# Re-splitting the pair rows of the CIN stage into new groups, with the linear term carried by a constant row and the group-1 PSUM banks handled per quad

A Trainium2 kernel in raw Bass, reviewed for correctness before it was run.

## The reference

~~~python
import numpy as np
import jax
import jax.numpy as jnp
def _softmax(x, axis=-1):
    return jax.nn.softmax(x, axis=axis)
def _gelu(x):
    return jax.nn.gelu(x, approximate=True)
def _silu(x):
    return jax.nn.silu(x)
def _sigmoid(x):
    return jax.nn.sigmoid(x)
def _layernorm(x, axis=-1, eps=1e-05):
    m = jnp.mean(x, axis=axis, keepdims=True)
    v = jnp.var(x, axis=axis, keepdims=True)
    return (x - m) / jnp.sqrt(v + eps)
def _scatter_add(tgt, idx, src, axis=0):
    return tgt.at[idx].add(src)
def _segment_sum(src, seg, n):
    return jax.ops.segment_sum(src, seg, n)
kernel_name = 'mk_dlrm_tower_d1_rec_r8_c4f279'
def setup_inputs(seed: int=0):
    np.random.seed(seed)
    _w = jnp.asarray
    def _rec_inputs():
        import jax
        import jax.numpy as jnp
        _tk = jax.random.key(seed)
        dense_ctx = jax.random.normal(jax.random.fold_in(_tk, 190), (1024, 16), jnp.float32)
        ids = jnp.stack([jax.random.randint(jax.random.fold_in(_tk, 200 + f), (1024,), 0, v, jnp.int32) for f, v in enumerate([1000, 12500, 1250, 1000, 125000, 1250, 1000, 1250, 1000, 1250, 12500, 1000, 1250, 12500, 125000, 12500, 12500, 12500, 12500, 1250, 125000, 1250, 1000, 12500, 1000, 1000])], axis=1)
        tbl_0 = 0.05 * jax.random.normal(jax.random.fold_in(_tk, 500 + 0), (1000, 32), jnp.float32)
        tbl_1 = 0.05 * jax.random.normal(jax.random.fold_in(_tk, 500 + 1), (12500, 32), jnp.float32)
        tbl_2 = 0.05 * jax.random.normal(jax.random.fold_in(_tk, 500 + 2), (1250, 32), jnp.float32)
        tbl_3 = 0.05 * jax.random.normal(jax.random.fold_in(_tk, 500 + 3), (1000, 32), jnp.float32)
        tbl_4 = 0.05 * jax.random.normal(jax.random.fold_in(_tk, 500 + 4), (125000, 32), jnp.float32)
        tbl_5 = 0.05 * jax.random.normal(jax.random.fold_in(_tk, 500 + 5), (1250, 32), jnp.float32)
        tbl_6 = 0.05 * jax.random.normal(jax.random.fold_in(_tk, 500 + 6), (1000, 32), jnp.float32)
        tbl_7 = 0.05 * jax.random.normal(jax.random.fold_in(_tk, 500 + 7), (1250, 32), jnp.float32)
        tbl_8 = 0.05 * jax.random.normal(jax.random.fold_in(_tk, 500 + 8), (1000, 32), jnp.float32)
        tbl_9 = 0.05 * jax.random.normal(jax.random.fold_in(_tk, 500 + 9), (1250, 32), jnp.float32)
        tbl_10 = 0.05 * jax.random.normal(jax.random.fold_in(_tk, 500 + 10), (12500, 32), jnp.float32)
        tbl_11 = 0.05 * jax.random.normal(jax.random.fold_in(_tk, 500 + 11), (1000, 32), jnp.float32)
        tbl_12 = 0.05 * jax.random.normal(jax.random.fold_in(_tk, 500 + 12), (1250, 32), jnp.float32)
        tbl_13 = 0.05 * jax.random.normal(jax.random.fold_in(_tk, 500 + 13), (12500, 32), jnp.float32)
        tbl_14 = 0.05 * jax.random.normal(jax.random.fold_in(_tk, 500 + 14), (125000, 32), jnp.float32)
        tbl_15 = 0.05 * jax.random.normal(jax.random.fold_in(_tk, 500 + 15), (12500, 32), jnp.float32)
        tbl_16 = 0.05 * jax.random.normal(jax.random.fold_in(_tk, 500 + 16), (12500, 32), jnp.float32)
        tbl_17 = 0.05 * jax.random.normal(jax.random.fold_in(_tk, 500 + 17), (12500, 32), jnp.float32)
        tbl_18 = 0.05 * jax.random.normal(jax.random.fold_in(_tk, 500 + 18), (12500, 32), jnp.float32)
        tbl_19 = 0.05 * jax.random.normal(jax.random.fold_in(_tk, 500 + 19), (1250, 32), jnp.float32)
        tbl_20 = 0.05 * jax.random.normal(jax.random.fold_in(_tk, 500 + 20), (125000, 32), jnp.float32)
        tbl_21 = 0.05 * jax.random.normal(jax.random.fold_in(_tk, 500 + 21), (1250, 32), jnp.float32)
        tbl_22 = 0.05 * jax.random.normal(jax.random.fold_in(_tk, 500 + 22), (1000, 32), jnp.float32)
        tbl_23 = 0.05 * jax.random.normal(jax.random.fold_in(_tk, 500 + 23), (12500, 32), jnp.float32)
        tbl_24 = 0.05 * jax.random.normal(jax.random.fold_in(_tk, 500 + 24), (1000, 32), jnp.float32)
        tbl_25 = 0.05 * jax.random.normal(jax.random.fold_in(_tk, 500 + 25), (1000, 32), jnp.float32)
        _rk = jax.random.fold_in(_tk, 7)
        W_top1 = 0.0606339 * jax.random.normal(jax.random.fold_in(_tk, 801), (272, 512), jnp.float32)
        W_top2 = 0.0441942 * jax.random.normal(jax.random.fold_in(_tk, 802), (512, 256), jnp.float32)
        W_top3 = 0.0625 * jax.random.normal(jax.random.fold_in(_tk, 803), (256, 1), jnp.float32)
        b_top1 = jnp.zeros((512,), jnp.float32)
        b_top2 = jnp.zeros((256,), jnp.float32)
        return (dense_ctx, ids, tbl_0, tbl_1, tbl_2, tbl_3, tbl_4, tbl_5, tbl_6, tbl_7, tbl_8, tbl_9, tbl_10, tbl_11, tbl_12, tbl_13, tbl_14, tbl_15, tbl_16, tbl_17, tbl_18, tbl_19, tbl_20, tbl_21, tbl_22, tbl_23, tbl_24, tbl_25, W_top1, b_top1, W_top2, b_top2, W_top3)
    dense_ctx, ids, tbl_0, tbl_1, tbl_2, tbl_3, tbl_4, tbl_5, tbl_6, tbl_7, tbl_8, tbl_9, tbl_10, tbl_11, tbl_12, tbl_13, tbl_14, tbl_15, tbl_16, tbl_17, tbl_18, tbl_19, tbl_20, tbl_21, tbl_22, tbl_23, tbl_24, tbl_25, W_top1, b_top1, W_top2, b_top2, W_top3 = _rec_inputs()
    def _L0_rec_setup():
        import jax, jax.numpy as jnp
        import numpy as np
        M_FIELDS = 26
        H1 = 128
        H2 = 128
        BATCH = 256
        EMB_K = 32
        def _cin_layer(x_prev, x0, W, b):
            return jnp.einsum('bik,bjk,hij->bhk', x_prev, x0, W) + b[None, :, None]
        key = jax.random.key(seed)
        k0, k1, k2, k3, k4 = jax.random.split(key, 5)
        inputs = jax.random.normal(k0, (BATCH, M_FIELDS, EMB_K), dtype=jnp.float32)
        W1 = jax.random.normal(k1, (H1, M_FIELDS, M_FIELDS), dtype=jnp.float32) * 0.05
        b1 = jax.random.normal(k2, (H1,), dtype=jnp.float32) * 0.05
        W2 = jax.random.normal(k3, (H2, H1, M_FIELDS), dtype=jnp.float32) * 0.05
        b2 = jax.random.normal(k4, (H2,), dtype=jnp.float32) * 0.05
        return {'inputs': inputs, 'W1': W1, 'b1': b1, 'W2': W2, 'b2': b2}
    _L0_rec_all = _L0_rec_setup()
    _L0_rec_in = {k: v for k, v in _L0_rec_all.items() if k in ('W1', 'b1', 'W2', 'b2')}
    del _L0_rec_all
    return {'dense_ctx': dense_ctx, 'ids': ids, 'tbl_0': tbl_0, 'tbl_1': tbl_1, 'tbl_2': tbl_2, 'tbl_3': tbl_3, 'tbl_4': tbl_4, 'tbl_5': tbl_5, 'tbl_6': tbl_6, 'tbl_7': tbl_7, 'tbl_8': tbl_8, 'tbl_9': tbl_9, 'tbl_10': tbl_10, 'tbl_11': tbl_11, 'tbl_12': tbl_12, 'tbl_13': tbl_13, 'tbl_14': tbl_14, 'tbl_15': tbl_15, 'tbl_16': tbl_16, 'tbl_17': tbl_17, 'tbl_18': tbl_18, 'tbl_19': tbl_19, 'tbl_20': tbl_20, 'tbl_21': tbl_21, 'tbl_22': tbl_22, 'tbl_23': tbl_23, 'tbl_24': tbl_24, 'tbl_25': tbl_25, 'W_top1': W_top1, 'b_top1': b_top1, 'W_top2': W_top2, 'b_top2': b_top2, 'W_top3': W_top3, 'L0_rec_W1': _L0_rec_in['W1'], 'L0_rec_b1': _L0_rec_in['b1'], 'L0_rec_W2': _L0_rec_in['W2'], 'L0_rec_b2': _L0_rec_in['b2']}
def reference(dense_ctx, ids, tbl_0, tbl_1, tbl_2, tbl_3, tbl_4, tbl_5, tbl_6, tbl_7, tbl_8, tbl_9, tbl_10, tbl_11, tbl_12, tbl_13, tbl_14, tbl_15, tbl_16, tbl_17, tbl_18, tbl_19, tbl_20, tbl_21, tbl_22, tbl_23, tbl_24, tbl_25, W_top1, b_top1, W_top2, b_top2, W_top3, L0_rec_W1, L0_rec_b1, L0_rec_W2, L0_rec_b2):
    import jax
    import jax.numpy as jnp
    def _L0_rec_ref(inputs, W1, b1, W2, b2):
        import jax, jax.numpy as jnp
        import numpy as np
        M_FIELDS = 26
        H1 = 128
        H2 = 128
        BATCH = 256
        EMB_K = 32
        def _cin_layer(x_prev, x0, W, b):
            return jnp.einsum('bik,bjk,hij->bhk', x_prev, x0, W) + b[None, :, None]
        x1 = _cin_layer(inputs, inputs, W1, b1)
        x2 = _cin_layer(x1, inputs, W2, b2)
        res = jnp.concatenate([x1, x2], axis=1)
        return jnp.sum(res, axis=-1)
    e = jnp.stack([tbl_0[ids[:, 0]], tbl_1[ids[:, 1]], tbl_2[ids[:, 2]], tbl_3[ids[:, 3]], tbl_4[ids[:, 4]], tbl_5[ids[:, 5]], tbl_6[ids[:, 6]], tbl_7[ids[:, 7]], tbl_8[ids[:, 8]], tbl_9[ids[:, 9]], tbl_10[ids[:, 10]], tbl_11[ids[:, 11]], tbl_12[ids[:, 12]], tbl_13[ids[:, 13]], tbl_14[ids[:, 14]], tbl_15[ids[:, 15]], tbl_16[ids[:, 16]], tbl_17[ids[:, 17]], tbl_18[ids[:, 18]], tbl_19[ids[:, 19]], tbl_20[ids[:, 20]], tbl_21[ids[:, 21]], tbl_22[ids[:, 22]], tbl_23[ids[:, 23]], tbl_24[ids[:, 24]], tbl_25[ids[:, 25]]], axis=1)
    z = _L0_rec_ref(e, L0_rec_W1, L0_rec_b1, L0_rec_W2, L0_rec_b2)
    z = z.reshape(z.shape[0], -1)
    h = jnp.concatenate([z, dense_ctx], axis=1)
    h = jnp.maximum(h @ W_top1 + b_top1, 0.0)
    h = jnp.maximum(h @ W_top2 + b_top2, 0.0)
    y = h @ W_top3
    return y
_drawn_inputs = setup_inputs
def setup_inputs(seed=0):
    import zlib
    import numpy as np
    out = dict(_drawn_inputs(seed))
    spreads = {'b_top1': (0.0, 2.0), 'b_top2': (0.0, 0.8)}
    factors = {'tbl_0': 8.0,
     'tbl_1': 8.0,
     'tbl_2': 8.0,
     'tbl_3': 8.0,
     'tbl_4': 8.0,
     'tbl_5': 8.0,
     'tbl_6': 8.0,
     'tbl_7': 8.0,
     'tbl_8': 8.0,
     'tbl_9': 8.0,
     'tbl_10': 8.0,
     'tbl_11': 8.0,
     'tbl_12': 8.0,
     'tbl_13': 8.0,
     'tbl_14': 8.0,
     'tbl_15': 8.0,
     'tbl_16': 8.0,
     'tbl_17': 8.0,
     'tbl_18': 8.0,
     'tbl_19': 8.0,
     'tbl_20': 8.0,
     'tbl_21': 7.892,
     'tbl_22': 8.0,
     'tbl_23': 8.0,
     'tbl_24': 8.0,
     'tbl_25': 8.0,
     'L0_rec_W1': 7.81,
     'L0_rec_W2': 4.086,
     'dense_ctx': 5.608}
    for name, (base, spread) in spreads.items():
        noise = np.random.default_rng([zlib.crc32(name.encode()), seed]).standard_normal(out[name].shape)
        drawn = base * np.exp(spread * noise) if base else spread * noise
        out[name] = jnp.asarray(drawn.astype(out[name].dtype))
    for name, factor in factors.items():
        out[name] = (out[name] * factor).astype(out[name].dtype)
    return out
~~~

## The kernel before

This version passed the check below.

~~~python
from contextlib import ExitStack
import concourse.bass as bass
from concourse import mybir
F32 = mybir.dt.float32
I32 = mybir.dt.int32
U32 = mybir.dt.uint32
ALU = mybir.AluOpType
ACT = mybir.ActivationFunctionType
B = 1024
F = 26
K = 32
H = 128
DC = 16
N1 = 512
N2 = 256
TILE = 128
NT = B // TILE
Q = TILE // K
NB = K
QUAD = 4
OCT = 8
QUADS = NB // QUAD
OCTS = NB // OCT
BLOCK = 2 * TILE
NBLK = B // BLOCK
A = 18
T = 13
NBF = F - A
def first(y):
    return 0 if y < A else A
def group(y):
    return 1 if T <= y < A else 2
G1_PAIRS = sum(y + 1 for y in range(T, A))
G1_ROWS = G1_PAIRS + F
G2_ROWS = sum(y - first(y) + 1 for y in range(F) if group(y) == 2)
ROW = [sum(v - first(v) + 1 for v in range(y) if group(v) == group(y)) for y in range(F)]
PCOLS = G1_ROWS + G2_ROWS
L2 = F + 1
L1 = F - T + 1
CROSS = 4
S2 = L1
SLIN = L1 + L2
SCROSS = SLIN + 1
SLOTS = SCROSS + NBF // CROSS
CSLOTS = L1 + L2
ONES = [None, L1 - 1, S2 + L2 - 1]
PW = G2_ROWS
LAST_PIECES = 2
LAST = NBLK - 1
CUT = 13
MA = CUT * F
MB = MA + (F - CUT) * (F - CUT)
MW = MB + 1
def at(i, j):
    return F * i + j if i < CUT else MA + (F - CUT) * (i - CUT) + (j - CUT)
def step_i(i):
    return F if i < CUT else F - CUT
def parts(lo, hi):
    return [(u, v) for u, v in ((lo, min(hi, CUT)), (max(lo, CUT), hi)) if u < v]
def tower_kernel(nc, dense, ids, tables, wt1, bt1, wt2, bt2, wt3, cw1, cb1, cw2, cb2, out):
    with ExitStack() as ctx:
        def sb(name, shape, dt=F32):
            return ctx.enter_context(nc.sbuf_tensor(name, shape, dt))
        def bank(name):
            return ctx.enter_context(nc.psum_tensor(name, [128, 512], F32))
        def sem(name):
            return ctx.enter_context(nc.semaphore(name))
        CS_N = CSLOTS * TILE
        late, end = {}, 0
        for name, n in (("CS0", CS_N), ("P", NB * PCOLS), ("XT", F * NB), ("TW", SLOTS * H), ("CS1", CS_N),
                        ("H1T", N1 // 128 * BLOCK), ("H2T", N2 // 128 * BLOCK), ("ZT", 2 * BLOCK)):
            late[name] = (end, end + n)
            end += n
        M0, TC0 = late["P"][0], late["CS1"][0]
        assert M0 + F * MW <= TC0 and TC0 + SLOTS * PW <= end
        arena = sb("arena", [128, end])
        def cut(name, pattern, **sizes):
            return arena[:, late[name][0]:late[name][1]].rearrange(pattern, **sizes)
        CS = [cut("CS0", "p (l b) -> p l b", b=TILE), cut("CS1", "p (l b) -> p l b", b=TILE)]
        TW = cut("TW", "p (s h) -> p s h", h=H)
        M = arena[:, M0:M0 + F * MW].rearrange("p (l c) -> p l c", c=MW)
        Tc = arena[:, TC0:TC0 + SLOTS * PW].rearrange("p (s c) -> p s c", c=PW)
        W2nat = arena[:, TC0:TC0 + H * F].rearrange("p (i l) -> p i l", l=F)
        H1T = cut("H1T", "p (c b) -> p c b", b=BLOCK)
        H2T = cut("H2T", "p (c b) -> p c b", b=BLOCK)
        ZT = cut("ZT", "p (c b) -> p c b", b=BLOCK)
        P = [sb("P0", [128, NB, PCOLS])[:], cut("P", "p (i c) -> p i c", c=PCOLS)]
        BD = [sb("BD0", [128, NB, Q, L2])[:], sb("BD1", [128, NB, Q, L2])[:]]
        XT = [sb("XT0", [128, F, NB])[:], cut("XT", "p (f i) -> p f i", i=NB)]
        W2T = sb("W2T", [128, F, H])
        E = sb("E", [128, 2, F, K])
        GX = sb("GX", [CROSS * A, NBF // CROSS, BLOCK])
        W1raw = sb("W1raw", [128, F, F])
        W1s = sb("W1s", [128, MW])
        ident = sb("ident", [128, 128])
        ids_all = sb("ids_all", [128, NT, F], I32)
        ids_now = sb("ids_now", [128, 2, F], I32)
        rows = sb("rows", [10, 128])
        cols = sb("cols", [128, 10])
        kb = sb("kb", [128, 2])
        densN = sb("densN", [128, NT, DC])
        densT = sb("densT", [DC, B])
        A1 = sb("A1", [128, 2, N1])
        A1d = sb("A1d", [DC, N1])
        A2 = sb("A2", [128, N1 // 128, N2])
        Y = W2T[0:1, 0:B // H, :].rearrange("p l h -> p (l h)")
        pC2 = [bank("pC2a"), bank("pC2b"), bank("pC2c")]
        pC1 = [bank("pC1a"), bank("pC1b")]
        pZ = bank("pZ")
        pH = [bank("pHa"), bank("pHb")]
        H1B = {0: pH, LAST: [pH[0]], LAST + 1: [pH[0]]}
        H2B = {0: pH[0], LAST: pH[1], LAST + 1: pC2[0]}
        YB = {0: pH[1], LAST: pC1[0], LAST + 1: pC2[1]}
        def cols_of(s):
            return slice(0, BLOCK) if s is None else slice(TILE * s, TILE * (s + 1))
        def c2_bank(j):
            return pC2[j % len(pC2)]
        def c2_before(j):
            return len(pC2) if j >= len(pC2) else QUADS + j - max(i for i in range(QUADS) if i % len(pC2) == j)
        ids_loaded = sem("ids_loaded")
        w1_loaded = sem("w1_loaded")
        w2_loaded = sem("w2_loaded")
        rows_loaded = sem("rows_loaded")
        dense_loaded = sem("dense_loaded")
        top_loaded = sem("top_loaded")
        ident_zero = sem("ident_zero")
        ident_ready = sem("ident_ready")
        ids_staged = sem("ids_staged")
        gathers_begun = sem("gathers_begun")
        gathered = [[sem(f"gathered_{h}_{s}") for h in ("low", "high")] for s in ("even", "odd")]
        zeroed = sem("zeroed")
        w1_step = sem("w1_step")
        pre_psum = sem("pre_psum")
        pre_out = sem("pre_out")
        tc_step = sem("tc_step")
        xt_ready = sem("xt_ready")
        bd_ready = sem("bd_ready")
        p_ready = sem("p_ready")
        c2_done = sem("c2_done")
        c1_done = sem("c1_done")
        c2_out = sem("c2_out")
        c1_out = sem("c1_out")
        gx_ready = sem("gx_ready")
        z_psum = sem("z_psum")
        z_out = sem("z_out")
        h1_psum = sem("h1_psum")
        h1_out = sem("h1_out")
        h2_psum = sem("h2_psum")
        h2_out = sem("h2_out")
        y_psum = sem("y_psum")
        y_out = sem("y_out")
        stored = sem("stored")
        four = lambda n: [list(range(x, min(x + 4, n))) for x in range(0, n, 4)]
        prep1 = [("cols", [0])] + [("w2t", g) for g in four(F)] + [("m", [l]) for l in range(F)]
        prep1 += [("dense", g) for g in four(NT)]
        prep2 = [("tw", g) for g in four(SLOTS)]
        prep = prep1 + prep2
        BANKS1 = [*pC2, *pC1, pZ, *pH]
        BANKS2 = [pZ, *pH]
        N_PREP1 = len(prep1)
        N_PREP = len(prep)
        W2T_OUT = 1 + len(four(F))
        M_OUT = W2T_OUT + F
        def prep_bank(i):
            return BANKS1[i % len(BANKS1)] if i < N_PREP1 else BANKS2[(i - N_PREP1) % len(BANKS2)]
        block = ctx.enter_context(nc.Block())
        @block.sync
        def _(sp):
            sp.dma_start(ids_all[:], ids.rearrange("(t p) f -> p t f", p=TILE)).then_inc(ids_loaded, 16)
            sp.dma_start(W2nat, cw2).then_inc(w2_loaded, 16)
            sp.dma_start(W1raw[:], cw1).then_inc(w1_loaded, 16)
            sp.dma_start(rows[0:4, :], bt1.rearrange("(a b) -> a b", b=128)).then_inc(rows_loaded, 16)
            sp.dma_start(rows[4:6, :], bt2.rearrange("(a b) -> a b", b=128)).then_inc(rows_loaded, 16)
            sp.dma_start(rows[6:8, :], wt3.rearrange("(a b) o -> a (b o)", b=128)).then_inc(rows_loaded, 16)
            sp.dma_start(rows[8:9, :], cb1.rearrange("(a b) -> a b", a=1)).then_inc(rows_loaded, 16)
            sp.dma_start(rows[9:10, :], cb2.rearrange("(a b) -> a b", a=1)).then_inc(rows_loaded, 16)
            sp.dma_start(densN[:], dense.rearrange("(t p) f -> p t f", p=TILE)).then_inc(dense_loaded, 16)
            sp.dma_start(A1[:], wt1[0:2 * H, :].rearrange("(c p) n -> p c n", p=128)).then_inc(top_loaded, 16)
            sp.dma_start(A1d[:], wt1[2 * H:2 * H + DC, :]).then_inc(top_loaded, 16)
            sp.dma_start(A2[:], wt2.rearrange("(c p) n -> p c n", p=128)).then_inc(top_loaded, 16)
            def cross(turn, octs, s=None, begin=False):
                sp.wait_ge(c1_out, octs)
                if not begin:
                    sp.wait_ge(z_psum, turn)
                for y in range(NBF):
                    for t in range(2) if s is None else [s]:
                        sp.dma_start(GX[A * (y % CROSS):A * (y % CROSS + 1), y // CROSS, cols_of(t)],
                                     CS[t][G1_PAIRS:G1_PAIRS + A, A - T + y, :]).then_inc(gx_ready, 16)
            cross(0, 2 * OCTS, begin=True)
            with sp.Fori(1, LAST) as n:
                cross(n, 2 * OCTS * (n + 1))
            for s in range(2):
                cross(LAST + s, 2 * OCTS * LAST + OCTS * (s + 1), s)
            sp.wait_ge(y_out, NBLK + 1)
            sp.dma_start(out.rearrange("b o -> o b"), Y).then_inc(stored, 16)
            sp.wait_ge(stored, 16)
        @block.gpsimd
        def _(pool):
            nc.gpsimd.memset(ident[:], 0.0).then_inc(ident_zero, 1)
            pool.wait_ge(ident_zero, 1)
            nc.gpsimd.affine_select(out=ident[:], in_=ident[:], compare_op=ALU.not_equal, fill=1.0, base=0,
                                    pattern=[[-1, 128]], channel_multiplier=1).then_inc(ident_ready, 1)
            pool.wait_ge(ids_loaded, 16)
            def tile(n, s, begin):
                if not begin:
                    for h in range(2):
                        pool.wait_ge(gathered[s][h], 16 * T * n)
                nc.gpsimd.tensor_copy(ids_now[:, s, :],
                                      ids_all[:, bass.ds(2 * n + s, 1), :].rearrange("p o f -> p (o f)")
                                      ).then_inc(ids_staged, 1)
                pool.wait_ge(ids_staged, 2 * n + s + 1)
                if not begin:
                    pool.wait_ge(xt_ready, 2 * (2 * n + s - 1))
                pool.sem_inc(gathers_begun, 1)
                for f in range(F):
                    nc.gpsimd.indirect_dma_start(
                        out=E[:, s, f, :], out_offset=None, in_=tables[f],
                        in_offset=bass.IndirectOffsetOnAxis(ap=ids_now[:, s, f:f + 1].bitcast(U32), axis=0),
                    ).then_inc(gathered[s][f // T], 16)
            for s in range(2):
                tile(0, s, True)
            with pool.Fori(1, NBLK) as n:
                for s in range(2):
                    tile(n, s, False)
        @block.vector
        def _(dve):
            dve.wait_ge(w1_loaded, 16)
            w1t = W1raw[:].rearrange("p i j -> p j i")
            nc.vector.tensor_tensor(W1s[:, 0:MA].rearrange("p (i j) -> p i j", j=F), W1raw[:, 0:CUT, :],
                                    w1t[:, 0:CUT, :], ALU.add).then_inc(w1_step, 1)
            nc.vector.tensor_tensor(W1s[:, MA:MB].rearrange("p (i j) -> p i j", j=F - CUT), W1raw[:, CUT:F, CUT:F],
                                    w1t[:, CUT:F, CUT:F], ALU.add).then_inc(w1_step, 1)
            dve.wait_ge(w1_step, 2)
            flat = W1raw[:].rearrange("p i j -> p (i j)")
            nc.vector.tensor_copy(W1s[:, 0:MA:F + 1], flat[:, 0:MA:F + 1]).then_inc(w1_step, 1)
            nc.vector.tensor_copy(W1s[:, MA:MB:F - CUT + 1], flat[:, (F + 1) * CUT::F + 1]).then_inc(w1_step, 1)
            dve.wait_ge(pre_out, 1)
            nc.vector.tensor_copy(W1s[:, MB:MW], cols[:, 8:9]).then_inc(w1_step, 1)
            nc.vector.tensor_scalar(kb[:], cols[:, 8:10], float(K), None, ALU.mult).then_inc(w1_step, 1)
            for s in range(2):
                nc.vector.memset(BD[s], 0.0).then_inc(zeroed, 1)
            dve.wait_ge(zeroed, 2)
            for s in range(2):
                for q in range(Q):
                    nc.vector.memset(BD[s][K * q:K * q + K, :, q, F], 1.0).then_inc(zeroed, 1)
            dve.wait_ge(pre_out, W2T_OUT)
            nc.vector.memset(Tc, 0.0).then_inc(zeroed, 1)
            dve.wait_ge(zeroed, 3 + 2 * Q)
            dve.wait_ge(w1_step, 6)
            for y in range(F):
                for u, v in parts(first(y), y + 1):
                    r = ROW[y] + u - first(y)
                    nc.vector.tensor_copy(Tc[:, ONES[group(y)], r:r + v - u],
                                          W1s[:, at(u, y):at(v - 1, y) + 1:step_i(u)])
                for u, v in parts(0, A) if y >= A else []:
                    r = A * ((y - A) % CROSS) + u
                    nc.vector.tensor_copy(Tc[:, SCROSS + (y - A) // CROSS, r:r + v - u],
                                          W1s[:, at(u, y):at(v - 1, y) + 1:step_i(u)])
            def m_view(offset, *dims):
                return bass.AP(tensor=M.tensor, offset=M.offset + offset, ap=[list(M.ap[0]), *map(list, dims)])
            def fold():
                dve.wait_ge(pre_out, M_OUT)
                nc.vector.tensor_copy(Tc[:, SLIN, G1_PAIRS:G1_ROWS], M[:, :, MB])
                for y in range(F):
                    slot = (lambda z: S2 + z) if group(y) == 2 else (lambda z: z - T)
                    for u, v in parts(first(y), y + 1):
                        r, n = ROW[y] + u - first(y), v - u
                        last = nc.vector.tensor_copy(Tc[:, slot(y), r:r + n],
                                                     m_view(y * MW + at(u, y), (step_i(u), n)))
                        if y < F - 1:
                            last = nc.vector.tensor_tensor(
                                Tc[:, slot(y + 1):slot(F - 1) + 1, r:r + n],
                                m_view((y + 1) * MW + at(u, y), (MW, F - 1 - y), (step_i(u), n)),
                                m_view(y * MW + at(u, y + 1), (1, F - 1 - y), (step_i(u), n)), ALU.add)
                    for u, v in parts(0, A) if y >= A else []:
                        n = y - A + 1
                        last = nc.vector.tensor_tensor(
                            Tc[:, S2 + u:S2 + v, ROW[y]:ROW[y] + n],
                            m_view(u * MW + at(A, y), (MW, v - u), (step_i(A), n)),
                            m_view(A * MW + at(u, y), (step_i(u), v - u), (MW, n)), ALU.add)
                last.then_inc(tc_step, 1)
                dve.wait_ge(tc_step, 1)
                for y in range(F):
                    slot = (lambda z: S2 + z) if group(y) == 2 else (lambda z: z - T)
                    n = y - first(y)
                    if n == 0:
                        continue
                    t = Tc[:, slot(y):slot(F - 1) + 1, ROW[y]:ROW[y] + n]
                    last = nc.vector.tensor_tensor(
                        t, t, m_view(first(y) * MW + at(y, y), (1, F - y), (MW, n)), ALU.add)
                    for u, v in parts(0, A) if y >= A else []:
                        t = Tc[:, S2 + u:S2 + v, ROW[y]:ROW[y] + n]
                        last = nc.vector.tensor_tensor(
                            t, t, m_view(y * MW + at(u, A), (step_i(u), v - u), (1, n)), ALU.add)
                last.then_inc(tc_step, 1)
            def tile(n, s, begin, pieces=1):
                t = 2 * n + s
                def layout(h):
                    f = slice(T * h, T * (h + 1))
                    dve.wait_ge(gathered[s][h], 16 * T * (n + 1))
                    nc.vector.transpose(XT[s][:, f].rearrange("p f i -> p (f i)"),
                                        E[:, s, f].rearrange("p f k -> p (f k)")).then_inc(xt_ready, 1)
                    dve.wait_ge(xt_ready, 2 * t + h + 1)
                    if h == 0 and not begin:
                        dve.wait_ge(c1_done, OCTS * (t - 1))
                    for q in range(Q):
                        r = slice(K * q, K * q + K)
                        last = nc.vector.tensor_copy(BD[s][r, :, q, f], XT[s][r, f].rearrange("p f i -> p i f"))
                    return last
                def products(h, i0, i1):
                    x_if = XT[s][:, :, i0:i1].rearrange("p f i -> p i f")
                    nc.vector.tensor_copy(P[s][:, i0:i1, G1_PAIRS + T * h:G1_PAIRS + T * (h + 1)],
                                          x_if[:, :, T * h:T * (h + 1)])
                    for y in range(T * h, T * (h + 1)):
                        r = ROW[y] + (G1_ROWS if group(y) == 2 else 0)
                        w = y - first(y) + 1
                        last = nc.vector.tensor_tensor(
                            P[s][:, i0:i1, r:r + w], x_if[:, :, first(y):y + 1],
                            XT[s][:, y, i0:i1].unsqueeze(2).broadcast_to([128, i1 - i0, w]), ALU.mult)
                    return last
                layout(0)
                products(0, 0, NB)
                layout(1).then_inc(bd_ready, 1)
                for i in range(pieces):
                    products(1, NB // pieces * i, NB // pieces * (i + 1)).then_inc(p_ready, 1)
            tile(0, 0, True)
            fold()
            dve.wait_ge(tc_step, 2)
            tile(0, 1, True)
            with dve.Fori(1, LAST) as n:
                for s in range(2):
                    tile(n, s, False)
            tile(LAST, 0, False)
            tile(LAST, 1, False, pieces=LAST_PIECES)
        @block.scalar
        def _(act):
            def empty(lo, hi):
                for i in range(lo, hi):
                    kind, g = prep[i]
                    src = prep_bank(i)
                    act.wait_ge(pre_psum, i + 1)
                    if kind == "cols":
                        last = nc.scalar.copy(cols[:], src[:, 0:10])
                    elif kind == "w2t":
                        last = nc.scalar.copy(W2T[:, g[0]:g[-1] + 1, :],
                                              src[:, 0:len(g) * H].rearrange("p (l h) -> p l h", h=H))
                    elif kind == "m":
                        last = nc.scalar.copy(M[:, g[0], :], src[:, 0:MW])
                    elif kind == "dense":
                        for x, t in enumerate(g):
                            last = nc.scalar.copy(
                                densT[:, t * TILE:(t + 1) * TILE].rearrange("p (i q) -> p q i", q=Q),
                                src[0:DC, x * TILE:(x + 1) * TILE].rearrange("p (q i) -> p q i", q=Q))
                    else:
                        last = nc.scalar.copy(TW[0:PW, g[0]:g[-1] + 1, :],
                                              src[0:PW, 0:len(g) * H].rearrange("p (s h) -> p s h", h=H))
                    last.then_inc(pre_out, 1)
            def tile(n, s):
                for j in range(QUADS):
                    act.wait_ge(c2_done, QUADS * (2 * n + s) + j + 1)
                    nc.scalar.copy(CS[s][0:G2_ROWS, S2:CSLOTS, Q * QUAD * j:Q * QUAD * (j + 1)].rearrange("p l b -> p b l"),
                                   c2_bank(j)[0:G2_ROWS, 0:QUAD * Q * L2].rearrange("p (b l) -> p b l", l=L2)
                                   ).then_inc(c2_out, 1)
                    if j % 2:
                        o = j // 2
                        act.wait_ge(c1_done, OCTS * (2 * n + s) + o + 1)
                        nc.scalar.copy(CS[s][0:G1_ROWS, 0:S2, Q * OCT * o:Q * OCT * (o + 1)].rearrange("p l b -> p b l"),
                                       pC1[o % 2][0:G1_ROWS, 0:OCT * Q * L1].rearrange("p (b l) -> p b l", l=L1)
                                       ).then_inc(c1_out, 1)
            def z_rows(turn, s=None):
                act.wait_ge(z_psum, turn + 1)
                for d in range(2):
                    last = nc.scalar.activation(ZT[:, d, cols_of(s)], pZ[:, BLOCK * d:BLOCK * (d + 1)][:, cols_of(s)],
                                                ACT.Identity, bias=kb[:, d:d + 1])
                last.then_inc(z_out, 1)
            def mlp1(turn, banks_before, k=0, s=None):
                w = BLOCK if s is None else TILE
                per = 512 // w
                for c, src in enumerate(H1B[k]):
                    act.wait_ge(h1_psum, banks_before + c + 1)
                    for d in range(per):
                        last = nc.scalar.activation(H1T[:, per * c + d, cols_of(s)], src[:, w * d:w * (d + 1)], ACT.Relu,
                                                    bias=cols[:, per * c + d:per * c + d + 1])
                    last.then_inc(h1_out, 1)
            def mlp2(turn, k=0, s=None):
                w = BLOCK if s is None else TILE
                act.wait_ge(h2_psum, turn + 1)
                for d in range(2):
                    last = nc.scalar.activation(H2T[:, d, cols_of(s)], H2B[k][:, w * d:w * (d + 1)], ACT.Relu,
                                                bias=cols[:, 4 + d:5 + d])
                last.then_inc(h2_out, 1)
            def mlp3(turn, n, k=0, s=None):
                act.wait_ge(y_psum, turn + 1)
                for x, t in enumerate(range(2) if s is None else [s]):
                    last = nc.scalar.copy(
                        Y[:, bass.ds(n * BLOCK + t * TILE, TILE)].rearrange("p (q i) -> p i q", q=Q),
                        YB[k][0:1, x * TILE:(x + 1) * TILE].rearrange("p (i q) -> p i q", q=Q))
                last.then_inc(y_out, 1)
            empty(0, N_PREP1)
            tile(0, 0)
            empty(N_PREP1, N_PREP)
            tile(0, 1)
            z_rows(0)
            with act.Fori(1, LAST) as n:
                tile(n, 0)
                mlp1(n - 1, 2 * (n - 1))
                tile(n, 1)
                mlp2(n - 1)
                z_rows(n)
                mlp3(n - 1, n - 1)
            tile(LAST, 0)
            mlp1(LAST - 1, 2 * (LAST - 1))
            z_rows(LAST, 0)
            mlp2(LAST - 1)
            mlp3(LAST - 1, LAST - 1)
            tile(LAST, 1)
            mlp1(LAST, 2 * LAST, LAST, 0)
            z_rows(LAST + 1, 1)
            mlp2(LAST, LAST, 0)
            mlp1(LAST + 1, 2 * LAST + 1, LAST + 1, 1)
            mlp3(LAST, LAST, LAST, 0)
            mlp2(LAST + 1, LAST + 1, 1)
            mlp3(LAST + 1, LAST, LAST + 1, 1)
        @block.tensor
        def _(pe):
            def fill(lo, hi):
                for i in range(lo, hi):
                    kind, g = prep[i]
                    dst = prep_bank(i)
                    back = i - (len(BANKS1) if i < N_PREP1 else len(BANKS2))
                    if back >= 0:
                        pe.wait_ge(pre_out, back + 1)
                    if kind == "cols":
                        pe.wait_ge(rows_loaded, 16 * 5)
                        last = nc.tensor.transpose(dst[:, 0:10], rows[:], ident[0:10, 0:10])
                    elif kind == "w2t":
                        pe.wait_ge(w2_loaded, 16)
                        for x, l in enumerate(g):
                            last = nc.tensor.transpose(dst[:, x * H:(x + 1) * H], W2nat[:, :, l], ident[:])
                    elif kind == "m":
                        if g[0] == 0:
                            pe.wait_ge(w1_step, 5)
                            pe.wait_ge(pre_out, W2T_OUT)
                        last = nc.tensor.matmul(dst[:, 0:MW], W2T[:, g[0], :], W1s[:], start=True, stop=True)
                    elif kind == "dense":
                        pe.wait_ge(dense_loaded, 16)
                        for x, t in enumerate(g):
                            last = nc.tensor.transpose(dst[0:DC, x * TILE:(x + 1) * TILE], densN[:, t, :], ident[:])
                    else:
                        pe.wait_ge(tc_step, 2)
                        for x, s in enumerate(g):
                            last = nc.tensor.transpose(dst[0:PW, x * H:(x + 1) * H], Tc[:, s, :], ident[:])
                    last.then_inc(pre_psum, 1)
            def tile(n, s, begin, pieces=1):
                t = 2 * n + s
                pe.wait_ge(bd_ready, t + 1)
                for i in range(NB):
                    if i % (NB // pieces) == 0:
                        pe.wait_ge(p_ready, t + i // (NB // pieces) + 1)
                    j, o = i // QUAD, i // OCT
                    if i % QUAD == 0 and not (begin and s == 0 and j < len(pC2)):
                        pe.wait_ge(c2_out, QUADS * t + j + 1 - c2_before(j))
                    at2 = Q * L2 * (i % QUAD)
                    mm = nc.tensor.matmul(c2_bank(j)[0:G2_ROWS, at2:at2 + Q * L2].rearrange("p (q l) -> p q l", l=L2),
                                          P[s][:, i, G1_ROWS:PCOLS], BD[s][:, i, :, :], start=True, stop=True)
                    if i % QUAD == QUAD - 1:
                        mm.then_inc(c2_done, 1)
                    if i % OCT == 0 and not (begin and s == 0 and o < 2):
                        pe.wait_ge(c1_out, OCTS * t + o - 1)
                    at1 = Q * L1 * (i % OCT)
                    mm = nc.tensor.matmul(pC1[o % 2][0:G1_ROWS, at1:at1 + Q * L1].rearrange("p (q l) -> p q l", l=L1),
                                          P[s][:, i, 0:G1_ROWS], BD[s][:, i, :, T:L2], start=True, stop=True)
                    if i % OCT == OCT - 1:
                        mm.then_inc(c1_done, 1)
            def z_rows(quads, octs, crossed, s=None):
                pe.wait_ge(c2_out, quads)
                pe.wait_ge(c1_out, octs)
                z1, z2 = pZ[:, 0:BLOCK][:, cols_of(s)], pZ[:, BLOCK:2 * BLOCK][:, cols_of(s)]
                apart = late["CS1"][0] - late["CS0"][0]
                def mm(z, rows_, slot, c, **flags):
                    if s is None:
                        z = z.rearrange("p (s b) -> p s b", s=2)
                        v = CS[0][0:rows_, c, :]
                        v = bass.AP(tensor=v.tensor, offset=v.offset, ap=[list(v.ap[0]), [apart, 2], [1, TILE]])
                    else:
                        v = CS[s][0:rows_, c, :]
                    return nc.tensor.matmul(z, TW[0:rows_, slot, :], v, **flags)
                mm(z2, G1_ROWS, SLIN, ONES[1], start=True, stop=False)
                for l in range(L1 - 1):
                    mm(z2, G1_PAIRS, l, l, start=False, stop=False)
                for l in range(L2 - 1):
                    mm(z2, G2_ROWS, S2 + l, S2 + l, start=False, stop=(l == L2 - 2))
                mm(z1, G1_PAIRS, ONES[1], ONES[1], start=True, stop=False)
                mm(z1, G2_ROWS, ONES[2], ONES[2], start=False, stop=False)
                pe.wait_ge(gx_ready, crossed)
                for c in range(NBF // CROSS):
                    last = nc.tensor.matmul(z1, TW[0:CROSS * A, SCROSS + c, :], GX[:, c, cols_of(s)], start=False,
                                            stop=(c == NBF // CROSS - 1))
                last.then_inc(z_psum, 1)
            def mlp1(turn, n, k=0, s=None):
                pe.wait_ge(z_out, turn + 1)
                w = BLOCK if s is None else TILE
                per = 512 // w
                dense_cols = densT[:, bass.ds(n * BLOCK + (s or 0) * TILE, w)]
                for c in range(N1 // 128):
                    o = H1B[k][c // per][:, w * (c % per):w * (c % per + 1)]
                    m = slice(128 * c, 128 * (c + 1))
                    nc.tensor.matmul(o, A1[:, 0, m], ZT[:, 0, cols_of(s)], start=True, stop=False)
                    nc.tensor.matmul(o, A1[:, 1, m], ZT[:, 1, cols_of(s)], start=False, stop=False)
                    last = nc.tensor.matmul(o, A1d[:, m], dense_cols, start=False, stop=True)
                    if c % per == per - 1:
                        last.then_inc(h1_psum, 1)
            def mlp2(turn, banks, k=0, s=None):
                w = BLOCK if s is None else TILE
                pe.wait_ge(h1_out, banks)
                for d in range(N2 // 128):
                    for c in range(N1 // 128):
                        last = nc.tensor.matmul(H2B[k][:, w * d:w * (d + 1)], A2[:, c, 128 * d:128 * (d + 1)],
                                                H1T[:, c, cols_of(s)], start=(c == 0), stop=(c == N1 // 128 - 1))
                last.then_inc(h2_psum, 1)
            def mlp3(turn, k=0, s=None):
                w = BLOCK if s is None else TILE
                pe.wait_ge(h2_out, turn + 1)
                for d in range(N2 // 128):
                    last = nc.tensor.matmul(YB[k][0:1, 0:w], cols[:, 6 + d:7 + d], H2T[:, d, cols_of(s)],
                                            start=(d == 0), stop=(d == N2 // 128 - 1))
                last.then_inc(y_psum, 1)
            X_BLK = 16 * 2 * NBF
            Q_BLK, O_BLK = 2 * QUADS, 2 * OCTS
            pe.wait_ge(ident_ready, 1)
            fill(0, N_PREP1)
            pe.wait_ge(pre_out, N_PREP1)
            tile(0, 0, True)
            fill(N_PREP1, N_PREP)
            tile(0, 1, True)
            pe.wait_ge(pre_out, N_PREP)
            pe.wait_ge(top_loaded, 16 * 3)
            z_rows(Q_BLK, O_BLK, X_BLK)
            with pe.Fori(1, LAST) as n:
                tile(n, 0, False)
                mlp1(n - 1, n - 1)
                tile(n, 1, False)
                mlp2(n - 1, 2 * n)
                z_rows(Q_BLK * (n + 1), O_BLK * (n + 1), X_BLK * (n + 1))
                mlp3(n - 1)
            tile(LAST, 0, False)
            mlp1(LAST - 1, LAST - 1)
            z_rows(Q_BLK * LAST + QUADS, O_BLK * LAST + OCTS, X_BLK * LAST + X_BLK // 2, 0)
            mlp2(LAST - 1, 2 * LAST)
            mlp3(LAST - 1)
            tile(LAST, 1, False, LAST_PIECES)
            mlp1(LAST, LAST, LAST, 0)
            z_rows(Q_BLK * NBLK, O_BLK * NBLK, X_BLK * NBLK, 1)
            mlp2(LAST, 2 * LAST + 1, LAST, 0)
            mlp1(LAST + 1, LAST, LAST + 1, 1)
            mlp3(LAST, LAST, 0)
            mlp2(LAST + 1, 2 * LAST + 2, LAST + 1, 1)
            mlp3(LAST + 1, LAST + 1, 1)
_TABLES = [f"tbl_{f}" for f in range(26)]
_OTHERS = ["dense_ctx", "ids", "W_top1", "b_top1", "W_top2", "b_top2", "W_top3",
           "L0_rec_W1", "L0_rec_b1", "L0_rec_W2", "L0_rec_b2"]
def kernel(**inputs):
    import numpy as _np
    import concourse.bacc as _bacc
    from concourse import mybir as _mybir
    from concourse.bass_utils import run_bass_kernel_spmd as _run
    nc = _bacc.Bacc("TRN2", target_bir_lowering=False, num_devices=1)
    arrays, aps = {}, {}
    for name in _TABLES + _OTHERS:
        a = _np.ascontiguousarray(inputs[name])
        arrays[f"in_{name}"] = a
        aps[name] = nc.dram_tensor(f"in_{name}", a.shape, _mybir.dt.from_np(a.dtype), kind="ExternalInput").ap()
    y = nc.dram_tensor("out_y", (1024, 1), _mybir.dt.float32, kind="ExternalOutput").ap()
    o = {n: aps[n] for n in _OTHERS}
    tower_kernel(nc, o["dense_ctx"], o["ids"], [aps[t] for t in _TABLES], o["W_top1"], o["b_top1"], o["W_top2"],
                 o["b_top2"], o["W_top3"], o["L0_rec_W1"], o["L0_rec_b1"], o["L0_rec_W2"], o["L0_rec_b2"], y)
    r = _run(nc, [arrays], core_ids=[0])
    return r.results[0]["out_y"]
~~~

## The change

The field split moves from A=18, T=13 to A=15, T=10, so the product matrix P narrows from 233 to 202 columns and DVE computes fewer pair products. The linear term of the second layer no longer needs its own slot: a constant 1.0 column in P gives the sum of each field as one more group-2 row, and group 1 keeps only the A field rows that the cross pairs use. Group 1 now has 17 output columns per sample, so its PSUM banks are filled and emptied per quad instead of per oct. The cross pairs are packed eight to a slot with a shorter last slot, and the arena is laid out again to fit.

~~~diff
--- before.py
+++ after.py
@@ -17,35 +17,35 @@
 NT = B // TILE
 Q = TILE // K
 NB = K
 QUAD = 4
-OCT = 8
 QUADS = NB // QUAD
-OCTS = NB // OCT
 BLOCK = 2 * TILE
 NBLK = B // BLOCK
-A = 18
-T = 13
+HF = F // 2
+A = 15
+T = 10
 NBF = F - A
 def first(y):
     return 0 if y < A else A
 def group(y):
     return 1 if T <= y < A else 2
 G1_PAIRS = sum(y + 1 for y in range(T, A))
-G1_ROWS = G1_PAIRS + F
-G2_ROWS = sum(y - first(y) + 1 for y in range(F) if group(y) == 2)
+G1_ROWS = G1_PAIRS + A
+G2_PAIRS = sum(y - first(y) + 1 for y in range(F) if group(y) == 2)
+G2_ROWS = G2_PAIRS + 1
 ROW = [sum(v - first(v) + 1 for v in range(y) if group(v) == group(y)) for y in range(F)]
 PCOLS = G1_ROWS + G2_ROWS
 L2 = F + 1
 L1 = F - T + 1
-CROSS = 4
+CROSS = 8
 S2 = L1
-SLIN = L1 + L2
-SCROSS = SLIN + 1
-SLOTS = SCROSS + NBF // CROSS
 CSLOTS = L1 + L2
+SCROSS = CSLOTS
+CROSS_ROWS = [A * min(CROSS, NBF - c) for c in range(0, NBF, CROSS)]
+SLOTS = SCROSS + len(CROSS_ROWS)
 ONES = [None, L1 - 1, S2 + L2 - 1]
-PW = G2_ROWS
+PW = max(G1_ROWS, G2_ROWS, *CROSS_ROWS)
 LAST_PIECES = 2
 LAST = NBLK - 1
 CUT = 13
 MA = CUT * F
@@ -66,10 +66,10 @@
         def sem(name):
             return ctx.enter_context(nc.semaphore(name))
         CS_N = CSLOTS * TILE
         late, end = {}, 0
-        for name, n in (("CS0", CS_N), ("P", NB * PCOLS), ("XT", F * NB), ("TW", SLOTS * H), ("CS1", CS_N),
-                        ("H1T", N1 // 128 * BLOCK), ("H2T", N2 // 128 * BLOCK), ("ZT", 2 * BLOCK)):
+        for name, n in (("CS0", CS_N), ("P", NB * PCOLS), ("XT", F * NB), ("TW", SLOTS * H), ("ZT", 2 * BLOCK),
+                        ("CS1", CS_N), ("H1T", N1 // 128 * BLOCK), ("H2T", N2 // 128 * BLOCK)):
             late[name] = (end, end + n)
             end += n
         M0, TC0 = late["P"][0], late["CS1"][0]
         assert M0 + F * MW <= TC0 and TC0 + SLOTS * PW <= end
@@ -88,9 +88,9 @@
         BD = [sb("BD0", [128, NB, Q, L2])[:], sb("BD1", [128, NB, Q, L2])[:]]
         XT = [sb("XT0", [128, F, NB])[:], cut("XT", "p (f i) -> p f i", i=NB)]
         W2T = sb("W2T", [128, F, H])
         E = sb("E", [128, 2, F, K])
-        GX = sb("GX", [CROSS * A, NBF // CROSS, BLOCK])
+        GX = sb("GX", [CROSS * A, len(CROSS_ROWS), BLOCK])
         W1raw = sb("W1raw", [128, F, F])
         W1s = sb("W1s", [128, MW])
         ident = sb("ident", [128, 128])
         ids_all = sb("ids_all", [128, NT, F], I32)
@@ -177,21 +177,21 @@
             sp.dma_start(densN[:], dense.rearrange("(t p) f -> p t f", p=TILE)).then_inc(dense_loaded, 16)
             sp.dma_start(A1[:], wt1[0:2 * H, :].rearrange("(c p) n -> p c n", p=128)).then_inc(top_loaded, 16)
             sp.dma_start(A1d[:], wt1[2 * H:2 * H + DC, :]).then_inc(top_loaded, 16)
             sp.dma_start(A2[:], wt2.rearrange("(c p) n -> p c n", p=128)).then_inc(top_loaded, 16)
-            def cross(turn, octs, s=None, begin=False):
-                sp.wait_ge(c1_out, octs)
+            def cross(turn, quads, s=None, begin=False):
+                sp.wait_ge(c1_out, quads)
                 if not begin:
                     sp.wait_ge(z_psum, turn)
                 for y in range(NBF):
                     for t in range(2) if s is None else [s]:
                         sp.dma_start(GX[A * (y % CROSS):A * (y % CROSS + 1), y // CROSS, cols_of(t)],
                                      CS[t][G1_PAIRS:G1_PAIRS + A, A - T + y, :]).then_inc(gx_ready, 16)
-            cross(0, 2 * OCTS, begin=True)
+            cross(0, 2 * QUADS, begin=True)
             with sp.Fori(1, LAST) as n:
-                cross(n, 2 * OCTS * (n + 1))
+                cross(n, 2 * QUADS * (n + 1))
             for s in range(2):
-                cross(LAST + s, 2 * OCTS * LAST + OCTS * (s + 1), s)
+                cross(LAST + s, 2 * QUADS * LAST + QUADS * (s + 1), s)
             sp.wait_ge(y_out, NBLK + 1)
             sp.dma_start(out.rearrange("b o -> o b"), Y).then_inc(stored, 16)
             sp.wait_ge(stored, 16)
         @block.gpsimd
@@ -203,9 +203,9 @@
             pool.wait_ge(ids_loaded, 16)
             def tile(n, s, begin):
                 if not begin:
                     for h in range(2):
-                        pool.wait_ge(gathered[s][h], 16 * T * n)
+                        pool.wait_ge(gathered[s][h], 16 * HF * n)
                 nc.gpsimd.tensor_copy(ids_now[:, s, :],
                                       ids_all[:, bass.ds(2 * n + s, 1), :].rearrange("p o f -> p (o f)")
                                       ).then_inc(ids_staged, 1)
                 pool.wait_ge(ids_staged, 2 * n + s + 1)
@@ -215,9 +215,9 @@
                 for f in range(F):
                     nc.gpsimd.indirect_dma_start(
                         out=E[:, s, f, :], out_offset=None, in_=tables[f],
                         in_offset=bass.IndirectOffsetOnAxis(ap=ids_now[:, s, f:f + 1].bitcast(U32), axis=0),
-                    ).then_inc(gathered[s][f // T], 16)
+                    ).then_inc(gathered[s][f // HF], 16)
             for s in range(2):
                 tile(0, s, True)
             with pool.Fori(1, NBLK) as n:
                 for s in range(2):
@@ -236,17 +236,18 @@
             nc.vector.tensor_copy(W1s[:, MA:MB:F - CUT + 1], flat[:, (F + 1) * CUT::F + 1]).then_inc(w1_step, 1)
             dve.wait_ge(pre_out, 1)
             nc.vector.tensor_copy(W1s[:, MB:MW], cols[:, 8:9]).then_inc(w1_step, 1)
             nc.vector.tensor_scalar(kb[:], cols[:, 8:10], float(K), None, ALU.mult).then_inc(w1_step, 1)
+            nc.vector.memset(P[0][:, :, PCOLS - 1:PCOLS], 1.0).then_inc(zeroed, 1)
             for s in range(2):
                 nc.vector.memset(BD[s], 0.0).then_inc(zeroed, 1)
-            dve.wait_ge(zeroed, 2)
+            dve.wait_ge(zeroed, 3)
             for s in range(2):
                 for q in range(Q):
                     nc.vector.memset(BD[s][K * q:K * q + K, :, q, F], 1.0).then_inc(zeroed, 1)
             dve.wait_ge(pre_out, W2T_OUT)
             nc.vector.memset(Tc, 0.0).then_inc(zeroed, 1)
-            dve.wait_ge(zeroed, 3 + 2 * Q)
+            dve.wait_ge(zeroed, 4 + 2 * Q)
             dve.wait_ge(w1_step, 6)
             for y in range(F):
                 for u, v in parts(first(y), y + 1):
                     r = ROW[y] + u - first(y)
@@ -259,9 +260,9 @@
             def m_view(offset, *dims):
                 return bass.AP(tensor=M.tensor, offset=M.offset + offset, ap=[list(M.ap[0]), *map(list, dims)])
             def fold():
                 dve.wait_ge(pre_out, M_OUT)
-                nc.vector.tensor_copy(Tc[:, SLIN, G1_PAIRS:G1_ROWS], M[:, :, MB])
+                nc.vector.tensor_copy(Tc[:, S2:S2 + F, G2_PAIRS], M[:, :, MB])
                 for y in range(F):
                     slot = (lambda z: S2 + z) if group(y) == 2 else (lambda z: z - T)
                     for u, v in parts(first(y), y + 1):
                         r, n = ROW[y] + u - first(y), v - u
@@ -295,24 +296,24 @@
                 last.then_inc(tc_step, 1)
             def tile(n, s, begin, pieces=1):
                 t = 2 * n + s
                 def layout(h):
-                    f = slice(T * h, T * (h + 1))
-                    dve.wait_ge(gathered[s][h], 16 * T * (n + 1))
+                    f = slice(HF * h, HF * (h + 1))
+                    dve.wait_ge(gathered[s][h], 16 * HF * (n + 1))
                     nc.vector.transpose(XT[s][:, f].rearrange("p f i -> p (f i)"),
                                         E[:, s, f].rearrange("p f k -> p (f k)")).then_inc(xt_ready, 1)
                     dve.wait_ge(xt_ready, 2 * t + h + 1)
                     if h == 0 and not begin:
-                        dve.wait_ge(c1_done, OCTS * (t - 1))
+                        dve.wait_ge(c1_done, QUADS * (t - 1))
                     for q in range(Q):
                         r = slice(K * q, K * q + K)
                         last = nc.vector.tensor_copy(BD[s][r, :, q, f], XT[s][r, f].rearrange("p f i -> p i f"))
                     return last
                 def products(h, i0, i1):
                     x_if = XT[s][:, :, i0:i1].rearrange("p f i -> p i f")
-                    nc.vector.tensor_copy(P[s][:, i0:i1, G1_PAIRS + T * h:G1_PAIRS + T * (h + 1)],
-                                          x_if[:, :, T * h:T * (h + 1)])
-                    for y in range(T * h, T * (h + 1)):
+                    u, v = (0, min(A, HF)) if h == 0 else (min(A, HF), A)
+                    nc.vector.tensor_copy(P[s][:, i0:i1, G1_PAIRS + u:G1_PAIRS + v], x_if[:, :, u:v])
+                    for y in range(HF * h, HF * (h + 1)):
                         r = ROW[y] + (G1_ROWS if group(y) == 2 else 0)
                         w = y - first(y) + 1
                         last = nc.vector.tensor_tensor(
                             P[s][:, i0:i1, r:r + w], x_if[:, :, first(y):y + 1],
@@ -325,8 +326,9 @@
                     products(1, NB // pieces * i, NB // pieces * (i + 1)).then_inc(p_ready, 1)
             tile(0, 0, True)
             fold()
             dve.wait_ge(tc_step, 2)
+            nc.vector.memset(P[1][:, :, PCOLS - 1:PCOLS], 1.0).then_inc(zeroed, 1)
             tile(0, 1, True)
             with dve.Fori(1, LAST) as n:
                 for s in range(2):
                     tile(n, s, False)
@@ -360,14 +362,12 @@
                     act.wait_ge(c2_done, QUADS * (2 * n + s) + j + 1)
                     nc.scalar.copy(CS[s][0:G2_ROWS, S2:CSLOTS, Q * QUAD * j:Q * QUAD * (j + 1)].rearrange("p l b -> p b l"),
                                    c2_bank(j)[0:G2_ROWS, 0:QUAD * Q * L2].rearrange("p (b l) -> p b l", l=L2)
                                    ).then_inc(c2_out, 1)
-                    if j % 2:
-                        o = j // 2
-                        act.wait_ge(c1_done, OCTS * (2 * n + s) + o + 1)
-                        nc.scalar.copy(CS[s][0:G1_ROWS, 0:S2, Q * OCT * o:Q * OCT * (o + 1)].rearrange("p l b -> p b l"),
-                                       pC1[o % 2][0:G1_ROWS, 0:OCT * Q * L1].rearrange("p (b l) -> p b l", l=L1)
-                                       ).then_inc(c1_out, 1)
+                    act.wait_ge(c1_done, QUADS * (2 * n + s) + j + 1)
+                    nc.scalar.copy(CS[s][0:G1_ROWS, 0:S2, Q * QUAD * j:Q * QUAD * (j + 1)].rearrange("p l b -> p b l"),
+                                   pC1[j % 2][0:G1_ROWS, 0:QUAD * Q * L1].rearrange("p (b l) -> p b l", l=L1)
+                                   ).then_inc(c1_out, 1)
             def z_rows(turn, s=None):
                 act.wait_ge(z_psum, turn + 1)
                 for d in range(2):
                     last = nc.scalar.activation(ZT[:, d, cols_of(s)], pZ[:, BLOCK * d:BLOCK * (d + 1)][:, cols_of(s)],
@@ -456,26 +456,26 @@
                 pe.wait_ge(bd_ready, t + 1)
                 for i in range(NB):
                     if i % (NB // pieces) == 0:
                         pe.wait_ge(p_ready, t + i // (NB // pieces) + 1)
-                    j, o = i // QUAD, i // OCT
+                    j = i // QUAD
                     if i % QUAD == 0 and not (begin and s == 0 and j < len(pC2)):
                         pe.wait_ge(c2_out, QUADS * t + j + 1 - c2_before(j))
                     at2 = Q * L2 * (i % QUAD)
                     mm = nc.tensor.matmul(c2_bank(j)[0:G2_ROWS, at2:at2 + Q * L2].rearrange("p (q l) -> p q l", l=L2),
                                           P[s][:, i, G1_ROWS:PCOLS], BD[s][:, i, :, :], start=True, stop=True)
                     if i % QUAD == QUAD - 1:
                         mm.then_inc(c2_done, 1)
-                    if i % OCT == 0 and not (begin and s == 0 and o < 2):
-                        pe.wait_ge(c1_out, OCTS * t + o - 1)
-                    at1 = Q * L1 * (i % OCT)
-                    mm = nc.tensor.matmul(pC1[o % 2][0:G1_ROWS, at1:at1 + Q * L1].rearrange("p (q l) -> p q l", l=L1),
+                    if i % QUAD == 0 and not (begin and s == 0 and j < len(pC1)):
+                        pe.wait_ge(c1_out, QUADS * t + j + 1 - len(pC1))
+                    at1 = Q * L1 * (i % QUAD)
+                    mm = nc.tensor.matmul(pC1[j % 2][0:G1_ROWS, at1:at1 + Q * L1].rearrange("p (q l) -> p q l", l=L1),
                                           P[s][:, i, 0:G1_ROWS], BD[s][:, i, :, T:L2], start=True, stop=True)
-                    if i % OCT == OCT - 1:
+                    if i % QUAD == QUAD - 1:
                         mm.then_inc(c1_done, 1)
-            def z_rows(quads, octs, crossed, s=None):
+            def z_rows(quads, crossed, s=None):
                 pe.wait_ge(c2_out, quads)
-                pe.wait_ge(c1_out, octs)
+                pe.wait_ge(c1_out, quads)
                 z1, z2 = pZ[:, 0:BLOCK][:, cols_of(s)], pZ[:, BLOCK:2 * BLOCK][:, cols_of(s)]
                 apart = late["CS1"][0] - late["CS0"][0]
                 def mm(z, rows_, slot, c, **flags):
                     if s is None:
@@ -484,19 +484,18 @@
                         v = bass.AP(tensor=v.tensor, offset=v.offset, ap=[list(v.ap[0]), [apart, 2], [1, TILE]])
                     else:
                         v = CS[s][0:rows_, c, :]
                     return nc.tensor.matmul(z, TW[0:rows_, slot, :], v, **flags)
-                mm(z2, G1_ROWS, SLIN, ONES[1], start=True, stop=False)
                 for l in range(L1 - 1):
-                    mm(z2, G1_PAIRS, l, l, start=False, stop=False)
+                    mm(z2, G1_PAIRS, l, l, start=(l == 0), stop=False)
                 for l in range(L2 - 1):
                     mm(z2, G2_ROWS, S2 + l, S2 + l, start=False, stop=(l == L2 - 2))
                 mm(z1, G1_PAIRS, ONES[1], ONES[1], start=True, stop=False)
-                mm(z1, G2_ROWS, ONES[2], ONES[2], start=False, stop=False)
+                mm(z1, G2_PAIRS, ONES[2], ONES[2], start=False, stop=False)
                 pe.wait_ge(gx_ready, crossed)
-                for c in range(NBF // CROSS):
-                    last = nc.tensor.matmul(z1, TW[0:CROSS * A, SCROSS + c, :], GX[:, c, cols_of(s)], start=False,
-                                            stop=(c == NBF // CROSS - 1))
+                for c, r in enumerate(CROSS_ROWS):
+                    last = nc.tensor.matmul(z1, TW[0:r, SCROSS + c, :], GX[0:r, c, cols_of(s)], start=False,
+                                            stop=(c == len(CROSS_ROWS) - 1))
                 last.then_inc(z_psum, 1)
             def mlp1(turn, n, k=0, s=None):
                 pe.wait_ge(z_out, turn + 1)
                 w = BLOCK if s is None else TILE
@@ -525,33 +524,33 @@
                     last = nc.tensor.matmul(YB[k][0:1, 0:w], cols[:, 6 + d:7 + d], H2T[:, d, cols_of(s)],
                                             start=(d == 0), stop=(d == N2 // 128 - 1))
                 last.then_inc(y_psum, 1)
             X_BLK = 16 * 2 * NBF
-            Q_BLK, O_BLK = 2 * QUADS, 2 * OCTS
+            Q_BLK = 2 * QUADS
             pe.wait_ge(ident_ready, 1)
             fill(0, N_PREP1)
             pe.wait_ge(pre_out, N_PREP1)
             tile(0, 0, True)
             fill(N_PREP1, N_PREP)
             tile(0, 1, True)
             pe.wait_ge(pre_out, N_PREP)
             pe.wait_ge(top_loaded, 16 * 3)
-            z_rows(Q_BLK, O_BLK, X_BLK)
+            z_rows(Q_BLK, X_BLK)
             with pe.Fori(1, LAST) as n:
                 tile(n, 0, False)
                 mlp1(n - 1, n - 1)
                 tile(n, 1, False)
                 mlp2(n - 1, 2 * n)
-                z_rows(Q_BLK * (n + 1), O_BLK * (n + 1), X_BLK * (n + 1))
+                z_rows(Q_BLK * (n + 1), X_BLK * (n + 1))
                 mlp3(n - 1)
             tile(LAST, 0, False)
             mlp1(LAST - 1, LAST - 1)
-            z_rows(Q_BLK * LAST + QUADS, O_BLK * LAST + OCTS, X_BLK * LAST + X_BLK // 2, 0)
+            z_rows(Q_BLK * LAST + QUADS, X_BLK * LAST + X_BLK // 2, 0)
             mlp2(LAST - 1, 2 * LAST)
             mlp3(LAST - 1)
             tile(LAST, 1, False, LAST_PIECES)
             mlp1(LAST, LAST, LAST, 0)
-            z_rows(Q_BLK * NBLK, O_BLK * NBLK, X_BLK * NBLK, 1)
+            z_rows(Q_BLK * NBLK, X_BLK * NBLK, 1)
             mlp2(LAST, 2 * LAST + 1, LAST, 0)
             mlp1(LAST + 1, LAST, LAST + 1, 1)
             mlp3(LAST, LAST, 0)
             mlp2(LAST + 1, 2 * LAST + 2, LAST + 1, 1)
~~~

## The check

The check is the build for the chip, then a run in the instruction-level simulator with its race detector on. The run must end, and the outputs must be finite and agree with the reference within bounds. The ways it can end:

A. it passes
B. a data race: two accesses to the same memory (SBUF, PSUM or DRAM) that nothing orders, a PSUM bank conflict among them
C. a semaphore race: a wait that different increments can meet, or an increment or clear that is not ordered with a wait and can change what the wait sees
D. deadlock or hang: instructions wait on each other for ever, whether the build finds the cycle, the simulator stops, or the run times out
E. NaN or inf turns up in an output or on the way
F. wrong values: finite, but they differ from the reference by more than the check allows
G. a read of memory that was never written or still holds another tile's data, or an access out of bounds
H. the build refuses the kernel: no space, an operand or instruction that the hardware rules do not allow, or a check of the builder such as low-precision accumulation
I. the chip stops the program with an error

## The review, before the run

**Sizes.** G1_PAIRS = 11+…+15 = 65 and G1_ROWS = 80. G2_PAIRS = 55+66 = 121 and G2_ROWS = 122, so PCOLS = 202. L1 = 17, CSLOTS = 44, CROSS_ROWS = [120, 45], SLOTS = 46, PW = 122. All row counts are at most 128. A group-1 quad takes 4·4·17 = 272 fp32 of a bank; an oct would take 544, so the change to quads is needed. Group 2 takes 432. SBUF use falls, because P0 shrinks by 3968 bytes per partition while the arena grows by 128.

**Arena overlays.** These deserve the least trust.
- The ranges are CS0 0–5632, P1 –12096, XT1 –12928, TW –18816, ZT –19328, CS1 –24960.
- M spans 5632–18840. It covers P1, XT1, TW and the first 24 columns of ZT, and it stops before W2nat and Tc at 19328.
- Tc has 46·122 = 5612 columns and lies inside CS1.
- TW is written only after PE's `pe.wait_ge(tc_step, 2)` and then `pre_psum`, so the DVE reads of M are over. ZT is written later still, after `z_psum`.
- CS1 is first written by ACT `tile(0, 1)`, after `empty(N_PREP1, N_PREP)` has seen every transpose of Tc.
- The ones column of P[1] is set after `dve.wait_ge(tc_step, 2)`, when M is dead. Nothing later writes column 201, since the last product ends at 80+110+11 = 201.

**Ones column.** P[0] is set before any tile. PE sees both columns through `bd_ready` and `p_ready`, which later instructions of the in-order DVE queue raise; the unsignalled product writes already rely on this. `zeroed` counts 3, then 8 more, then Tc, which is 12 = `4 + 2 * Q`. The thirteenth increment comes after the last wait on it.

**c1_done and c1_out.** There are eight increments per tile.
- PE reuses bank j%2 after `QUADS * t + j + 1 - len(pC1)` = 8t+j−1, which is exactly the emptying of quad 8t+j−2. Eight is even, so bank parity carries over tiles.
- ACT waits for 8t+j+1, and PE runs at most two quads ahead, so there is no cycle.
- DVE's `QUADS * (t - 1)` covers every matmul of tile t−2 before BD and P are rewritten.
- SP waits for 16(n+1), then 56 and 64 in the tail. PE waits for the same numbers in `z_rows`.

**Cross DMAs.** There are 22 per block, 352 increments, and 176 per half block in the tail. `z_psum` guards the reuse of GX. The source slots 5+y reach 15, below the ones slot 16. GX rows 0–119 of chunk 0 and 0–44 of chunk 1 are all written, and the matmul reads only `GX[0:r, c, …]`. CS is not overwritten until `z_psum`, which follows `gx_ready`.

**Gathers.** Every half split that used T = 13 now uses HF = 13: gather semaphore index, waits, layout and products. The field rows copy 0–12 in half 0 and 13–14 in half 1, each after its transpose.

**Coefficients.** For a triple a≤b≤c:
- b<A goes to pair (a,b), slot c.
- All three ≥A goes the same way.
- a<A≤b goes to pair (b,c), slot a.

Group-1 slots start at T, and c≥b≥T there. A = 15 stays above CUT = 13, so `step_i(A)` is still right. The linear coefficient sits at row 121 of slots S2..S2+25, and the z2 loop uses G2_ROWS there. z1 uses G2_PAIRS, so the ones-times-ones entry does not enter.

**PSUM flags.** z2 starts at `start=(l == 0)` and finishes before z1's start clears the bank's bits. As the Trainium skill's "PSUM — Partial Sum Buffer" says, a start clears bits and not data, so z2 keeps its sums.

**Operand rules.** K = 45 and K = 65 have a precedent in the K = 16 `A1d` matmul that accumulates with K = 128. The step `apart` = 19328 fits 16 bits. Compute operands start at partition 0 or at multiples of 32; only DMAs start at 65 or at 15k.

**Leftovers.** No use of OCT, OCTS, SLIN or O_BLK remains.

Chances: A 94%, B 1.5%, C 0.5%, D 1%, E 0.3%, F 1.2%, G 0.5%, H 0.8%, I 0.2%.

Forecast: A

## The result

The version passed the check.

## Why

The run shows only that the whole version passes. That each point below is needed is counted from the code; no slip named here was run.

**Arena.** `assert M0 + F * MW <= TC0 and TC0 + SLOTS * PW <= end` guards the sizes of the overlay, not the order of its uses. M runs from 5632 to 5632 + 26·508 = 18840. With ZT now ahead of CS1, TC0 is 19328. With the old order CS1 would start at 18816, 24 columns too early, and this assert would stop the build. M overlaps P[1], XT[1], TW and, newly, the first 24 columns of ZT. TW is written after `pe.wait_ge(tc_step, 2)` and the `pre_psum` that follows. ZT is written after `z_psum`, which comes later on PE. DVE has finished reading M by then.

**Constant column.** Column 201 of P[1] lies in M's space, and its memset stands after `dve.wait_ge(tc_step, 2)`. Placed beside the P[0] memset, nothing would have ordered it against ACT's copies of M into the same bytes, and a copy that came later would have overwritten it. The products end at column 200, so nothing replaces the ones. Row 121 of the quad result is then the field's sum over k, and `Tc[:, S2:S2 + F, G2_PAIRS]` holds its coefficient.

**`zeroed`.** The added memset comes first, so the waits rise to 3 and `4 + 2 * Q` = 12. With the old 2, the memset of BD[1] to 0.0 would not have been confirmed before the writes of 1.0 into it. With the old 11, the memset of Tc would not have been confirmed before the copies into Tc.

**Group 1 by quads.** One bank holds 4·4·17 = 272 columns; eight i's would need 544, above 512. Each tile raises `c1_done` and `c1_out` eight times. PE's `pe.wait_ge(c1_out, QUADS * t + j + 1 - len(pC1))` asks for 8t + j − 1, the emptying of quad j − 2, the last user of that bank. Eight is even, so this also holds across tiles. DVE's `QUADS * (t - 1)` covers all matmuls of tile t − 2 before BD[s] and P[s] are rewritten. A wait still counted in fours would have let DVE overwrite operands in use.

**The two meanings of T.** T had been both the group threshold and half of F. HF now takes the second role in the gather semaphores, their waits, `layout` and `products`. Had `products` kept T = 10, fields 20 to 25 would never have been multiplied, and PE would have read columns of P that no product had written.

**Cross rows.** The DMAs write GX rows 0–119 of chunk 0 and 0–44 of chunk 1. `GX[0:r, c, cols_of(s)]` reads exactly those. A fixed 120 rows would have read rows 45–119 of chunk 1, which nothing writes. A block raises `gx_ready` by 22·16 = 352, the value of `X_BLK`. `z_psum` orders the reuse of GX.

**Accumulation.** The removed SLIN matmul carried the start flag of z2; `start=(l == 0)` now carries it. Without it, z2 would have been added to what an earlier use of the bank left wherever the written-bits were still set. z1's own start comes after z2's last matmul; clearing the bits leaves z2's sums in place.

**Coefficients.** `step_i(A)` needs A ≥ CUT, since that view walks field rows from A upward with one step. Fifteen against thirteen keeps it. T below CUT is harmless, because `parts` splits the pair runs at CUT.

The evidence shows neither the error margin nor whether the version is faster.

## On a chip

A simulator pass leaves the chip's timing and the real PSUM bit state open. The PSUM page the review names says that written-bits outlive a kernel; by the code, each accumulation group in pZ opens with a start matmul, so none should depend on leftovers. No chip run is shown.

## The review in hindsight

The forecast was right. What decided it was counting each changed semaphore and range with the new constants: M ends at 18840 and Tc starts at 19328, `zeroed` reaches 3 and 12, `c1_out` is 8t+j−1 for the reuse of a group-1 bank, and GX rows end at 119 and 44. It also checked the new overlap of M with ZT, and traced the triples through the new split, which a check of synchronisation alone would have left out.

There is one omission. The review lists the new arena order but does not say why ZT moved. With the old order the M/Tc assert would have failed by 24 columns, so the layout holds by a choice made for these numbers and must be counted again when they change.

## What to carry to other kernels

When a tuning constant changes, look for places where it stood for something else that merely had the same value, as T did for half of F, and check that each use was moved to its own name. When the unit of a hand-off changes, recount the increments per trip and every wait on that semaphore on all engines. When an instruction is added or removed, see which count or start flag it carried. Overlaid buffers need their ranges recomputed with the new sizes, together with the order of last read and first write.
